# A change to a kernel

A Trainium2 kernel in Tile for eight cores. Each change is traced through the code before it is run; then its result is given, and at the end why.

## The inputs

From the reference program:

~~~python
kernel_name = 'mk_decoder_postln_d1_seqx_r8_08af9e'
~~~

The reference program's inputs, by name, type and shape, before any split over the cores:

~~~text
x: bfloat16 [2, 256, 512]
ctx_4096: bfloat16 [2, 512, 512]
L0_attn_A_log: bfloat16 [512, 16]
L0_attn_D: bfloat16 [512]
L0_attn_x_proj_w: bfloat16 [48, 512]
L0_attn_dt_proj_w: bfloat16 [512, 16]
L0_attn_dt_proj_b: bfloat16 [512]
L0_xattn_Wq: bfloat16 [512, 4096]
L0_xattn_Wk: bfloat16 [512, 1024]
L0_xattn_Wv: bfloat16 [512, 1024]
L0_xattn_Wo: bfloat16 [4096, 512]
L0_xattn_q_norm_w: bfloat16 [128]
L0_xattn_k_norm_w: bfloat16 [128]
L0_ffn_W_gate: bfloat16 [512, 8]
L0_ffn_b_gate: bfloat16 [8]
L0_ffn_W_e: bfloat16 [8, 512, 512]
L0_ffn_b_e: bfloat16 [8, 512]
~~~

## The kernel

This version passes the check below.

~~~python
from concourse import mybir
import concourse.bass as bass
BF = mybir.dt.bfloat16
FH = mybir.dt.float16
F32 = mybir.dt.float32
U32 = mybir.dt.uint32
I32 = mybir.dt.int32
ET = mybir.EngineType
ACT = mybir.ActivationFunctionType
ALU = mybir.AluOpType
RG = [list(range(8))]
def input_shard_spec():
    quad = ("core_b", "hbm")
    return {
        "x": ("core_a", None, None),
        "ctx_4096": ("core_a", None, None),
        "L0_attn_A_log": (quad, None),
        "L0_attn_D": (quad,),
        "L0_attn_dt_proj_w": (quad, None),
        "L0_attn_dt_proj_b": (quad,),
        "L0_xattn_Wq": (None, quad),
        "L0_xattn_Wk": (None, quad),
        "L0_xattn_Wv": (None, quad),
        "L0_xattn_Wo": (quad, None),
    }
BANK = 2048
LIMIT = 3600.0
class Pinned:
    def __init__(self, tc, engine):
        self.tc, self.engine, self.pinning = tc, engine, True
    def __getattr__(self, name):
        fn = getattr(self.engine, name)
        def call(*args, **kwargs):
            if not self.pinning:
                return fn(*args, **kwargs)
            return self.tc.keep_in_program_order(fn(*args, **kwargs))
        return call
def kernel(tc, ins, outs):
    nc = tc.nc
    V, S, P, T, SY = (Pinned(tc, e) for e in (nc.vector, nc.scalar, nc.gpsimd, nc.tensor, nc.sync))
    with tc.sbuf_pool(name="cst", bufs=1) as cst, tc.sbuf_pool(name="wrk", bufs=2) as wrk, \
            tc.psum_pool(name="ps", bufs=1) as ps:
        def bank(name, first, n=1, shape=(128, 512), dt=F32):
            return ps.tile(list(shape), dt, name=name, tag="bank%d_%d" % (first, n), bufs=n, offset=first * BANK)
        def misc(name, shape=(128, 512), dt=F32):
            return bank(name, 6, 2, shape, dt)
        def sb(shape, dt, name, tag=None):
            return cst.tile(list(shape), dt, name=name, tag=tag or name, bufs=1)
        def flat(ap):
            return ap.rearrange("p a b -> p (a b)")
        def after(dma, ins_):
            tc.add_manual_dep(dma.ins, ins_.ins.name,
                              mybir.DependencyInfo(mybir.DependencyClass.Sync, mybir.DependencyReason.DATA),
                              reason="load order")
        nc.scalar.preload_act_table_set("natural_log_exp_and_others")
        x_sb = sb([128, 2, 512], BF, "x_sb")
        for t in range(2):
            SY.dma_start(out=x_sb[:, t], in_=ins["x"][0, t * 128:(t + 1) * 128, :])
        xpw = sb([48, 512], BF, "xpw")
        SY.dma_start(out=xpw[:], in_=ins["L0_attn_x_proj_w"][:, :])
        dtw = sb([128, 16], BF, "dtw")
        S.dma_start(out=dtw[:], in_=ins["L0_attn_dt_proj_w"][:, :])
        alog = sb([128, 16], BF, "alog")
        S.dma_start(out=alog[:], in_=ins["L0_attn_A_log"][:, :])
        dtb = sb([1, 128], BF, "dtb")
        S.dma_start(out=dtb[:], in_=ins["L0_attn_dt_proj_b"][:].unsqueeze(0))
        dvec = sb([128, 1], BF, "dvec")
        SY.dma_start(out=dvec[:], in_=ins["L0_attn_D"][:].unsqueeze(1))
        qnw = sb([128, 1], BF, "qnw")
        SY.dma_start(out=qnw[:], in_=ins["L0_xattn_q_norm_w"][:].unsqueeze(1))
        knw = sb([128, 1], BF, "knw")
        SY.dma_start(out=knw[:], in_=ins["L0_xattn_k_norm_w"][:].unsqueeze(1))
        ctx = sb([128, 4, 512], BF, "ctx")
        SY.dma_start(out=ctx[:], in_=ins["ctx_4096"][0].rearrange("(t p) d -> p t d", p=128))
        wk = sb([128, 4, 256], BF, "wk")
        SY.dma_start(out=wk[:], in_=ins["L0_xattn_Wk"].rearrange("(k p) c -> p k c", p=128))
        wv = sb([128, 4, 256], BF, "wv")
        SY.dma_start(out=wv[:], in_=ins["L0_xattn_Wv"].rearrange("(k p) c -> p k c", p=128))
        wq = sb([128, 4, 1024], BF, "wq")
        SY.dma_start(out=wq[:], in_=ins["L0_xattn_Wq"].rearrange("(k p) c -> p k c", p=128))
        wo = sb([128, 8, 512], BF, "wo")
        wg = sb([128, 4, 8], BF, "wg")
        bg = sb([1, 8], BF, "bg")
        be = sb([8, 512], BF, "be")
        we = sb([128, 8, 4, 512], BF, "we")
        def load_expert(e, dep=None):
            d = SY.dma_start(out=we[:, e], in_=ins["L0_ffn_W_e"][e].rearrange("(k p) h -> p k h", p=128))
            if dep is not None:
                after(d, dep)
        load_expert(0)
        load_expert(1)
        onesb = sb([128, 256], BF, "onesb")
        V.memset(onesb[:], 1.0)
        eps5 = sb([128, 1], F32, "eps5")
        V.memset(eps5[:], 1e-5)
        kep = sb([128, 1], F32, "kep")
        V.memset(kep[:], 128e-6)
        kel = sb([128, 1], F32, "kel")
        V.memset(kel[:], 128e-11)
        quart = sb([1, 128], BF, "quart")
        V.memset(quart[:], 0.25)
        qep = sb([4, 1], F32, "qep")
        V.memset(qep[:], 1e-11)
        ident = sb([128, 128], BF, "ident")
        P.memset(ident[:], 1.0)
        P.affine_select(out=ident[:], in_=ident[:], pattern=[[-1, 128]], compare_op=ALU.is_equal,
                        fill=0.0, base=0, channel_multiplier=1)
        e1 = sb([128, 128, 16], FH, "e1")
        for c in range(4):
            P.tensor_copy(e1[:, c * 32:(c + 1) * 32, :],
                          ident[:, c * 32:(c + 1) * 32].unsqueeze(2).to_broadcast([128, 32, 16]))
        da = [sb([128, 8, 130], F32, "da%d" % c) for c in range(2)]
        ub = [[sb([128, 8, 130], FH, "ub%d%d" % (hf, c)) for c in range(2)] for hf in range(2)]
        for c in range(2):
            P.memset(da[c][:, :, 0:2], 0.0)
            P.memset(ub[0][c][:, :, 0:2], 0.0)
            P.memset(ub[1][c][:, :, 0:1], 0.0)
        fold = sb([128, 256], FH, "fold")
        P.memset(fold[:], 1.0)
        P.affine_select(out=fold[:], in_=fold[:], pattern=[[-16, 256]], compare_op=ALU.is_ge,
                        fill=0.0, base=2048, channel_multiplier=1)
        P.affine_select(out=fold[:], in_=fold[:], pattern=[[16, 256]], compare_op=ALU.is_ge,
                        fill=0.0, base=15 - 2048, channel_multiplier=-1)
        def warm(n, first, cols=256):
            w_ps = bank("warm", first, 1, (128, cols))
            for _ in range(n):
                T.matmul(w_ps[:], lhsT=onesb[:, 0:128], rhs=onesb[:, 0:cols], start=True, stop=True)
        warm(8, 5)
        pid = nc.vector.partition_id()
        identh = sb([128, 128], FH, "identh")
        V.tensor_copy(identh[:], ident[:])
        amat = sb([128, 16], F32, "amat")
        S.activation(amat[:], alog[:], ACT.Exp)
        amh = sb([128, 16], FH, "amh")
        S.mul(amh[:], amat[:], -1.0)
        ea = sb([128, 128, 16], FH, "ea")
        def build_ea(eng, c):
            eng.tensor_tensor(ea[:, c * 32:(c + 1) * 32, :],
                              identh[:, c * 32:(c + 1) * 32].unsqueeze(2).to_broadcast([128, 32, 16]),
                              amh[:].unsqueeze(1).to_broadcast([128, 32, 16]), ALU.mult)
        xT_ps = bank("xT_ps", 0, 1, (128, 4, 256), BF)
        xT = sb([128, 4, 256], BF, "xT")
        def turn_x(t):
            for k in range(4):
                T.transpose(xT_ps[:, k, t * 128:(t + 1) * 128], x_sb[:, t, k * 128:(k + 1) * 128], ident[:])
        def take_x(t):
            V.tensor_copy(xT[:, :, t * 128:(t + 1) * 128], xT_ps[:, :, t * 128:(t + 1) * 128])
        dtwT_ps = bank("dtwT_ps", 2, 1, (16, 128), BF)
        dtwT = sb([16, 128], BF, "dtwT")
        w2_ps = bank("w2_ps", 3, 1, (128, 4, 128))
        w2 = sb([128, 4, 128], FH, "w2")
        wp_ps = misc("wp_ps", (128, 4, 48), BF)
        turn_x(0)
        T.transpose(dtwT_ps[:], dtw[:], ident[:])
        S.copy(dtwT[:], dtwT_ps[:])
        turn_x(1)
        take_x(0)
        for k in range(4):
            T.matmul(w2_ps[:, k, :], lhsT=xpw[0:16, k * 128:(k + 1) * 128], rhs=dtwT[:], start=True, stop=True)
        S.copy(w2[:], w2_ps[:])
        take_x(1)
        for k in range(4):
            T.transpose(wp_ps[:, k, :], xpw[:, k * 128:(k + 1) * 128], ident[0:48, 0:48])
        wB = sb([128, 4, 8, 16], BF, "wB")
        wC = sb([128, 4, 8, 16], BF, "wC")
        V.tensor_copy(wB[:], wp_ps[:, :, 16:32].unsqueeze(2).to_broadcast([128, 4, 8, 16]))
        z_ps = bank("z_ps", 5, 1, (128, 256))
        for k in range(4):
            T.matmul(z_ps[:], lhsT=w2[:, k, :], rhs=xT[:, k, :], start=k == 0, stop=False)
        T.matmul(z_ps[:], lhsT=dtb[:], rhs=onesb[0:1, :], start=False, stop=True)
        xo = sb([128, 256], BF, "xo")
        V.tensor_copy(xo[:], xT[:, bass.ds(pid % 4, 1), :].rearrange("p a f -> p (a f)"))
        build_ea(V, 0)
        build_ea(V, 1)
        V.tensor_copy(wC[:], wp_ps[:, :, 32:48].unsqueeze(2).to_broadcast([128, 4, 8, 16]))
        za = sb([128, 256], F32, "za")
        dt = sb([128, 256], FH, "dt")
        u = sb([128, 256], FH, "u")
        def steps(hf):
            r = slice(hf * 128, hf * 128 + 128)
            S.activation(za[:, r], z_ps[:, r], ACT.Abs)
            S.activation(za[:, r], za[:, r], ACT.Exp, scale=-1.0)
            S.activation(za[:, r], za[:, r], ACT.Ln, bias=1.0)
        def steps_v(hf):
            r = slice(hf * 128, hf * 128 + 128)
            V.scalar_tensor_tensor(dt[:, r], z_ps[:, r], 0.0, za[:, r], ALU.max, ALU.add)
            V.tensor_tensor(u[:, r], dt[:, r], xo[:, r], ALU.mult)
        bc_ps = bank("bc_ps", 4, 1, (128, 2, 256))
        def project_bc(i, w):
            for k in range(4):
                T.matmul(bc_ps[:, i, :], lhsT=w[:, k].rearrange("p a b -> p (a b)"), rhs=xT[:, k, :],
                         start=k == 0, stop=k == 3)
        bcs = sb([128, 2, 256], FH, "bcs")
        steps(0)
        project_bc(0, wB)
        project_bc(1, wC)
        steps_v(0)
        S.copy(bcs[:, 0], bc_ps[:, 0])
        steps(1)
        S.copy(bcs[:, 1], bc_ps[:, 1])
        tsl = [slice(hf * 128, hf * 128 + 128) for hf in range(2)]
        da_ps, ub_ps, us, h, hc, y_ps = {}, {}, {}, {}, {}, {}
        def mm_da(hf, c):
            da_ps[hf, c] = ps.tile([128, 1024], F32, name="da_ps", tag="da", bufs=1, offset=0)
            for q in range(8):
                g = c * 8 + q
                T.matmul(da_ps[hf, c][:, q * 128:(q + 1) * 128], lhsT=flat(ea[:, g * 8:(g + 1) * 8, :]),
                         rhs=dt[:, tsl[hf]], start=True, stop=True)
        def mm_ub(hf, c):
            ub_ps[hf, c] = ps.tile([128, 1024], F32, name="ub_ps", tag="ub", bufs=1, offset=2 * BANK)
            for q in range(8):
                g = c * 8 + q
                T.matmul(ub_ps[hf, c][:, q * 128:(q + 1) * 128], lhsT=flat(e1[:, g * 8:(g + 1) * 8, :]),
                         rhs=u[:, tsl[hf]], start=True, stop=True)
        def decay(hf, c):
            S.activation(da[c][:, :, 2:130], da_ps[hf, c][:].rearrange("p (a b) -> p a b", a=8), ACT.Exp)
        def us_copy(hf, c):
            us[hf, c] = wrk.tile([128, 8, 128], FH, name="us")
            S.copy(flat(us[hf, c][:]), ub_ps[hf, c][:])
        def drive(eng, hf, c, direct=False):
            if hf:
                eng.tensor_copy(ub[hf][c][:, :, 1:2], h[0, c][:, :, 129:130])
            src = ub_ps[hf, c][:].rearrange("p (a b) -> p a b", a=8) if direct else us[hf, c][:]
            eng.tensor_tensor(ub[hf][c][:, :, 2:130], src,
                              bcs[:, 0:1, tsl[hf]].to_broadcast([128, 8, 128]), ALU.mult)
        def scan(hf, c):
            h[hf, c] = sb([128, 8, 130], FH, "h%d%d" % (hf, c))
            V.tensor_tensor_scan(flat(h[hf, c][:]), flat(da[c][:]), flat(ub[hf][c][:]), 0.0, ALU.mult, ALU.add)
        def read(eng, hf, c):
            hc[hf, c] = wrk.tile([128, 8, 128], FH, name="hc")
            eng.tensor_tensor(hc[hf, c][:], h[hf, c][:, :, 2:130],
                              bcs[:, 1:2, tsl[hf]].to_broadcast([128, 8, 128]), ALU.mult)
        def mm_y(hf, c):
            if c == 0:
                y_ps[hf] = bank("y_ps", 4, 1, (128, 128))
            for q in range(8):
                g = c * 8 + q
                T.matmul(y_ps[hf][:], lhsT=fold[:, 128 - g * 8:256 - g * 8], rhs=hc[hf, c][:, q, :],
                         start=g == 0, stop=g == 15)
        d1 = sb([128, 1], F32, "d1")
        sg = [sb([128, 8, 128], FH, "sg%d" % hf) for hf in range(2)]
        def exchange1(hf):
            s_own = sb([128, 128], FH, "s_own%d" % hf)
            V.scalar_tensor_tensor(s_own[:], xo[:, tsl[hf]], d1[:], y_ps[hf][:], ALU.mult, ALU.add)
            with tc.collective(replica_groups=RG, shared_outs=[sg[hf][:]], sems=1) as cc:
                (recv,) = cc.sems
                cc.remote_dma_broadcast_einops(sg[hf][:], s_own[:], remote_sem=recv, repeat="R p f -> S p R f")
                cc.wait_inc(recv, 16, acquire=[sg[hf][:]])
        cT = sb([128, 4, 512], BF, "cT")
        cT_ps = {}
        def mm_cT(k):
            cT_ps[k] = misc("cT_ps", (128, 512), BF)
            for t in range(4):
                T.transpose(cT_ps[k][:, t * 128:(t + 1) * 128], ctx[:, t, k * 128:(k + 1) * 128], ident[:])
        def cp_cT(k):
            S.copy(cT[:, k, :], cT_ps[k][:])
        kT = sb([128, 2, 768], FH, "kT")
        ksq = sb([128, 2, 768], BF, "ksq")
        vv = sb([128, 6, 2, 129], BF, "vv")
        rk = sb([128, 6, 2], F32, "rk")
        wqk = sb([128, 1], F32, "wqk")
        gate = sb([128, 1], F32, "gate")
        for c in (2, 3):
            build_ea(P, c)
        P.tensor_tensor(wqk[:], qnw[:], knw[:], ALU.mult)
        wsq = sb([128, 1], F32, "wsq")
        P.tensor_tensor(wsq[:], wqk[:], wqk[:], ALU.mult)
        identf = sb([128, 128], F32, "identf")
        P.tensor_copy(identf[:], ident[:])
        wb = sb([128, 128], F32, "wb")
        P.tensor_copy(wb[:], wsq[:].to_broadcast([128, 128]))
        zrow = sb([1, 258], BF, "zrow")
        P.memset(zrow[:], 0.0)
        mch = sb([128, 1], FH, "mch")
        P.memset(mch[:], 1.0 / 512)
        mcb = sb([128, 1], BF, "mcb")
        P.memset(mcb[:], 1.0 / 512)
        mean1 = sb([128, 128], FH, "mean1")
        P.memset(mean1[:], 1.0 / 512)
        mean1b = sb([128, 128], BF, "mean1b")
        P.memset(mean1b[:], 1.0 / 512)
        qcol = sb([128, 7], BF, "qcol")
        P.memset(qcol[:], 0.0)
        P.memset(qcol[:, 3:4], 1.0 / 128)
        qrow = sb([4, 4, 128], FH, "qrow")
        P.memset(qrow[:], 1.0)
        P.affine_select(out=qrow[:], in_=qrow[:], pattern=[[-1, 4], [0, 128]], compare_op=ALU.is_equal,
                        fill=0.0, base=0, channel_multiplier=1)
        erow = sb([8, 4, 2, 64], BF, "erow")
        P.memset(erow[:], 1.0)
        P.affine_select(out=erow[:], in_=erow[:], pattern=[[-2, 4], [-1, 2], [0, 64]], compare_op=ALU.is_equal,
                        fill=0.0, base=0, channel_multiplier=1)
        sel = sb([128, 2, 2, 2, 16], FH, "sel")
        P.memset(sel[:], 0.0)
        idv = identh[:].rearrange("p (b r t) -> p b r t", b=2, r=4)
        selv = sb([128, 2, 16], FH, "selv")
        P.tensor_add(selv[:], idv[:, :, 0], idv[:, :, 1])
        P.tensor_add(selv[:], selv[:], idv[:, :, 2])
        for hh in range(2):
            P.tensor_add(sel[:, hh, :, hh, :], selv[:], idv[:, :, 3])
        stk = sb([128, 64], FH, "stk")
        P.tensor_add(stk[:], identh[:, 0:64], identh[:, 64:128])
        iota = sb([128, 8], F32, "iota")
        for e in range(8):
            P.memset(iota[:, e:e + 1], float(e))
        for j in range(2):
            P.memset(vv[:, :, j, 128:129], 1.0)
        def warmer(n):
            warm(n, 5)
        def scale_keys(i0, i1, r, bias):
            ks = misc("ks_ps", (128, i1 - i0, 2))
            for i in range(i0, i1):
                for j in range(2):
                    T.matmul(ks[:, i - i0, j:j + 1], lhsT=ksq[:, j, i * 128:(i + 1) * 128],
                             rhs=qcol[:, 3:4], start=True, stop=True)
            S.activation(r[:], ks[:], ACT.Ln, scale=128.0, bias=bias)
            S.activation(rk[:, i0:i1], r[:], ACT.Exp, scale=-0.5, bias=gate[:])
        s4, ssq, xc, vr = {}, {}, {}, {}
        def arrive(hf):
            s4[hf] = sb([128, 4, 128], FH, "s4_%d" % hf)
            cp = V.tensor_copy(s4[hf][:], sg[hf][:, bass.ds((pid // 4) * 4, 4), :])
            return cp
        def mm_mean(hf):
            mu_ps = misc("mu_ps", (128, 128))
            for k in range(4):
                T.matmul(mu_ps[:], lhsT=mean1[:], rhs=s4[hf][:, k, :], start=k == 0, stop=k == 3)
            mu = wrk.tile([128, 128], FH, name="mu")
            S.copy(mu[:], mu_ps[:])
            return mu
        def centre(hf, mu):
            xc[hf] = sb([128, 4, 128], FH, "xc%d" % hf)
            V.tensor_tensor(xc[hf][:], s4[hf][:], mu[:].unsqueeze(1).to_broadcast([128, 4, 128]), ALU.subtract)
            ssq[hf] = wrk.tile([128, 4, 128], BF, name="ssq")
        def mm_k(j):
            k_ps = misc("k_ps")
            for k in range(4):
                T.matmul(k_ps[:], lhsT=wk[:, k, j * 128:(j + 1) * 128], rhs=cT[:, k, :], start=k == 0, stop=k == 3)
            S.copy(kT[:, j, 0:512], k_ps[:])
        v_ps = {}
        def mm_v(t):
            v_ps[t] = misc("v_ps", (128, 2, 128))
            for k in range(4):
                T.matmul(flat(v_ps[t][:]), lhsT=cT[:, k, t * 128:(t + 1) * 128], rhs=wv[:, k, :],
                         start=k == 0, stop=k == 3)
            S.copy(vv[:, t, :, 0:128], v_ps[t][:])
        mm_ub(0, 0)
        mm_da(0, 0)
        decay(0, 0)
        unsafe = sb([1, 1], I32, "unsafe")
        wm_ps = misc("wm_ps", (128, 128))
        T.matmul(wm_ps[:], lhsT=wb[:], rhs=identf[:], start=True, stop=True)
        wm = sb([128, 1], F32, "wm")
        drive(V, 0, 0, direct=True)
        scan(0, 0)
        steps_v(1)
        mm_da(0, 1)
        mm_ub(0, 1)
        decay(0, 1)
        us_copy(0, 1)
        mm_cT(0)
        cp_cT(0)
        mm_ub(1, 0)
        read(P, 0, 0)
        drive(V, 0, 1)
        mm_da(1, 0)
        us_copy(1, 0)
        scan(0, 1)
        drive(P, 1, 0)
        mm_ub(1, 1)
        decay(1, 0)
        us_copy(1, 1)
        mm_y(0, 0)
        mm_cT(1)
        read(V, 0, 1)
        mm_y(0, 1)
        drive(V, 1, 1)
        V.tensor_scalar_add(d1[:], dvec[:], 1.0)
        mm_da(1, 1)
        exchange1(0)
        decay(1, 1)
        cp_cT(1)
        mm_cT(2)
        cp_cT(2)
        mm_cT(3)
        cp_cT(3)
        V.reduce_max(wm[:], wm_ps[:], axis=mybir.AxisListType.X)
        scan(1, 0)
        mm_k(0)
        mm_k(1)
        P.tensor_tensor(ksq[:, 0, 0:512], kT[:, 0, 0:512], kT[:, 0, 0:512], ALU.mult)
        mm_v(0)
        mm_v(1)
        cp0 = arrive(0)
        d = SY.dma_start(out=wo[:], in_=ins["L0_xattn_Wo"].rearrange("(h p) c -> p h c", p=128))
        after(d, cp0)
        load_expert(2)
        scan(1, 1)
        read(P, 1, 0)
        mu0 = mm_mean(0)
        P.tensor_tensor(ksq[:, 1, 0:512], kT[:, 1, 0:512], kT[:, 1, 0:512], ALU.mult)
        mm_v(2)
        mm_v(3)
        centre(0, mu0)
        qh = sb([128, 2, 2, 4, 128], FH, "qh")
        q_ps, qs, qsq, var_ps = {}, {}, {}, {}
        def mm_q(hf, j, heads=range(4)):
            if heads[0] == 0:
                q_ps[j] = misc("q_ps", (128, 4, 128))
            for hh in heads:
                for k in range(4):
                    T.matmul(q_ps[j][:, hh, :], lhsT=wq[:, k, (4 * j + hh) * 128:(4 * j + hh + 1) * 128],
                             rhs=xc[hf][:, k, :], start=k == 0, stop=k == 3)
        def mm_var(hf):
            ps_ = misc("var_ps", (128, 256))
            for k in range(4):
                T.matmul(ps_[0:1, 0:128], lhsT=mcb[:], rhs=ssq[hf][:, k, :], start=k == 0, stop=k == 3)
            for k in range(4):
                T.matmul(ps_[:, 128:129], lhsT=ssq[hf][:, k, :], rhs=mcb[:], start=k == 0, stop=k == 3)
            var_ps[hf] = ps_
        def take_var(hf):
            vr[hf] = sb([1, 128], BF, "vr%d" % hf)
            V.tensor_scalar_mul(vr[hf][:], var_ps[hf][0:1, 0:128], 1e-6)
            ke = sb([128, 1], F32, "ke%d" % hf)
            V.tensor_scalar(ke[:], var_ps[hf][:, 128:129], 128e-6, 128e-11, ALU.mult, ALU.add)
            rs = sb([128, 1], F32, "rs%d" % hf)
            S.activation(rs[:], var_ps[hf][:, 128:129], ACT.Ln, bias=eps5[:])
            S.activation(rs[:], rs[:], ACT.Exp, scale=-0.5)
            return ke, rs
        def square_q(j):
            qsq[j] = wrk.tile([128, 4, 128], BF, name="qsq")
            S.activation(qsq[j][:], q_ps[j][:], ACT.Square)
        def take_q(j):
            qs[j] = wrk.tile([128, 4, 128], FH, name="qs")
            V.tensor_scalar_mul(qs[j][:], q_ps[j][:], wqk[:])
        rq = {}
        def mm_qn(hf, j):
            qn_ps = misc("qn_ps", (4, 128))
            for hh in range(4):
                T.matmul(qn_ps[:], lhsT=qcol[:, 3 - hh:7 - hh], rhs=qsq[j][:, hh, :], start=hh == 0, stop=False)
            T.matmul(qn_ps[:], lhsT=onesb[0:1, 0:4], rhs=vr[hf][:], start=False, stop=True)
            qn = wrk.tile([4, 128], F32, name="qn")
            S.activation(qn[:], qn_ps[:], ACT.Ln, bias=qep[:])
            rq[j] = wrk.tile([4, 128], FH, name="rq")
            S.activation(rq[j][:], qn[:], ACT.Exp, scale=-0.5)
        def norm_q(hf, j):
            rq_ps = misc("rq_ps", (128, 4, 128))
            for hh in range(4):
                T.matmul(rq_ps[:, hh, :], lhsT=qrow[:, hh, :], rhs=rq[j][:], start=True, stop=True)
            V.tensor_tensor(qh[:, hf, j], qs[j][:], rq_ps[:], ALU.mult)
        def latent_k(hf):
            off = 512 + hf * 128
            k_ps = misc("kl_ps", (128, 2, 128))
            for j in range(2):
                for k in range(4):
                    T.matmul(k_ps[:, j, :], lhsT=wk[:, k, j * 128:(j + 1) * 128], rhs=xc[hf][:, k, :],
                             start=k == 0, stop=k == 3)
            V.tensor_copy(kT[:, :, off:off + 128], k_ps[:])
            V.tensor_tensor(ksq[:, :, off:off + 128], kT[:, :, off:off + 128], kT[:, :, off:off + 128], ALU.mult)
        def latent_v(hf, rs):
            vl_ps = misc("vl_ps", (128, 2, 128))
            for k in range(4):
                T.matmul(flat(vl_ps[:]), lhsT=xc[hf][:, k, :], rhs=wv[:, k, :], start=k == 0, stop=k == 3)
            V.tensor_scalar_mul(vv[:, 4 + hf, :, 0:128], vl_ps[:], rs[:])
        def latent_scale(hf, ke):
            rl = wrk.tile([128, 1, 2], F32, name="rl")
            scale_keys(4 + hf, 5 + hf, rl, ke[:])
        oT = sb([128, 2, 8, 128], FH, "oT")
        o_ps, pts = {}, {}
        def mm_s(hf, j, i):
            s_ps = bank("s_ps", 0, 2)
            T.matmul(s_ps[:], lhsT=kT[:, j, i * 128:(i + 1) * 128],
                     rhs=qh[:, hf, j].rearrange("p a b -> p (a b)"), start=True, stop=True)
            pt = wrk.tile([128, 4, 128], BF, name="pt", bufs=4)
            S.activation(flat(pt[:]), s_ps[:], ACT.Exp, scale=rk[:, i, j:j + 1])
            pts[hf, j, i] = pt
        def mm_o(hf, j, i):
            if i == 0:
                o_ps[hf, j] = ps.tile([128, 2, 512], F32, name="o_ps", tag="o%d" % j, bufs=1,
                                      offset=(2 + 2 * j) * BANK)
                for a in range(2):
                    T.matmul(o_ps[hf, j][:, a, 0:258], lhsT=zrow[:, 0:128], rhs=zrow[:], start=True, stop=False)
            for hh in range(4):
                o = o_ps[hf, j][:, hh // 2, (hh % 2) * 129:(hh % 2) * 129 + 129]
                T.matmul(o, lhsT=pts[hf, j, i][:, hh, :], rhs=vv[:, i, j, :], start=False, stop=i == 5 and hh % 2 == 1)
        def attend(seq):
            prev = None
            for cur in seq:
                mm_s(*cur)
                if prev is not None:
                    mm_o(*prev)
                prev = cur
            return prev
        on = {}
        def normalise(hf, j):
            o = o_ps[hf, j][:, :, 0:258].rearrange("p a (b c) -> p a b c", b=2)
            rd = wrk.tile([128, 2, 2, 1], F32, name="rd")
            V.reciprocal(rd[:], o[:, :, :, 128:129])
            on[hf, j] = wrk.tile([128, 2, 2, 128], FH, name="on")
            for a in range(2):
                V.tensor_tensor(on[hf, j][:, a], o[:, a, :, 0:128], rd[:, a].to_broadcast([128, 2, 128]), ALU.mult)
        def turn(hf, j):
            t_ps = misc("oT_ps", (128, 4, 128), FH)
            for hh in range(4):
                T.transpose(t_ps[:, hh, :], on[hf, j][:, hh // 2, hh % 2, :], identh[:])
            V.tensor_copy(oT[:, hf, 4 * j:4 * j + 4, :], t_ps[:])
        part = sb([128, 2, 512], FH, "part")
        w_ps = {}
        def project(hf, j):
            if j == 0:
                w_ps[hf] = misc("w_ps")
            for hq in range(4 * j, 4 * j + 4):
                T.matmul(w_ps[hf][:], lhsT=oT[:, hf, hq, :], rhs=wo[:, hq, :], start=hq == 0, stop=hq == 7)
        S.activation(ssq[0][:], xc[0][:], ACT.Square)
        read(V, 1, 1)
        mm_y(1, 0)
        mm_q(0, 0, range(0, 2))
        mm_y(1, 1)
        exchange1(1)
        mm_q(0, 0, range(2, 4))
        square_q(0)
        mm_q(0, 1)
        take_q(0)
        V.tensor_scalar(gate[:], wm[:], LIMIT / 128, -1e4, ALU.is_gt, ALU.mult)
        V.tensor_scalar(unsafe[:], wm[0:1, :], LIMIT / 128, None, ALU.is_gt)
        mm_var(0)
        square_q(1)
        ke0, rs0 = take_var(0)
        mm_qn(0, 0)
        take_q(1)
        norm_q(0, 0)
        rt = sb([128, 4, 2], F32, "rt")
        scale_keys(0, 4, rt, kep[:])
        uns = nc.values_load(unsafe[:], engines=(ET.PE, ET.Activation, ET.DVE), min_val=0, max_val=1)
        mm_s(0, 0, 0)
        mm_qn(0, 1)
        cp1 = arrive(1)
        for e in range(3, 8):
            load_expert(e, cp1 if e == 3 else None)
        SY.dma_start(out=wg[:], in_=ins["L0_ffn_W_gate"].rearrange("(k p) e -> p k e", p=128))
        SY.dma_start(out=bg[:], in_=ins["L0_ffn_b_gate"][:].unsqueeze(0))
        SY.dma_start(out=be[:], in_=ins["L0_ffn_b_e"][:, :])
        norm_q(0, 1)
        mm_s(0, 0, 1)
        mm_o(0, 0, 0)
        mu1 = mm_mean(1)
        centre(1, mu1)
        V.tensor_tensor(ssq[1][:], xc[1][:], xc[1][:], ALU.mult)
        mm_s(0, 0, 2)
        mm_o(0, 0, 1)
        mm_q(1, 0)
        mm_s(0, 0, 3)
        mm_o(0, 0, 2)
        square_q(0)
        take_q(0)
        mm_q(1, 1)
        mm_s(0, 1, 0)
        mm_o(0, 0, 3)
        mm_s(0, 1, 1)
        mm_o(0, 1, 0)
        mm_var(1)
        ke1, rs1 = take_var(1)
        square_q(1)
        take_q(1)
        mm_qn(1, 0)
        mm_s(0, 1, 2)
        mm_o(0, 1, 1)
        latent_k(0)
        mm_s(0, 1, 3)
        mm_o(0, 1, 2)
        norm_q(1, 0)
        latent_v(0, rs0)
        mm_qn(1, 1)
        latent_scale(0, ke0)
        mm_s(0, 0, 4)
        mm_o(0, 1, 3)
        latent_k(1)
        norm_q(1, 1)
        mm_s(0, 1, 4)
        mm_o(0, 0, 4)
        latent_v(1, rs1)
        latent_scale(1, ke1)
        mm_s(0, 0, 5)
        mm_o(0, 1, 4)
        mm_s(0, 1, 5)
        mm_o(0, 0, 5)
        mm_s(1, 0, 0)
        mm_o(0, 1, 5)
        normalise(0, 0)
        mm_s(1, 0, 1)
        mm_o(1, 0, 0)
        normalise(0, 1)
        turn(0, 0)
        mm_s(1, 0, 2)
        mm_o(1, 0, 1)
        turn(0, 1)
        mm_s(1, 0, 3)
        mm_o(1, 0, 2)
        project(0, 0)
        mm_s(1, 0, 4)
        mm_o(1, 0, 3)
        project(0, 1)
        V.tensor_copy(part[:, 0, :], w_ps[0][:])
        mm_s(1, 0, 5)
        mm_o(1, 0, 4)
        mm_s(1, 1, 0)
        mm_o(1, 0, 5)
        normalise(1, 0)
        mm_s(1, 1, 1)
        mm_o(1, 1, 0)
        own = sb([128, 4, 2, 2, 16], FH, "own")
        for hf in range(2):
            V.tensor_copy(own[:, :, :, hf, :],
                          sg[hf][:].rearrange("p (b k) t -> p k b t", b=2)[:, :, :, bass.ds(pid * 16, 16)])
        turn(1, 0)
        mm_s(1, 1, 2)
        mm_o(1, 1, 1)
        def layer_norm(src, out, name, pieces=1):
            st = sb([64, 6], F32, "st_" + name)
            V.bn_stats(st[:], src[:])
            mv = sb([64, 2], F32, "mv_" + name)
            V.bn_aggr(mv[:], st[:])
            r = sb([64, 1], F32, "r_" + name)
            S.activation(r[:], mv[:, 1:2], ACT.Ln, bias=eps5[0:64, :])
            S.activation(r[:], r[:], ACT.Exp, scale=-0.5)
            n = 512 // pieces
            for i in range(pieces):
                V.tensor_scalar(out[:, i * n:(i + 1) * n], src[:, i * n:(i + 1) * n], mv[:, 0:1], r[:],
                                ALU.subtract, ALU.mult)
        xr_ps = misc("xr_ps", (64, 512), FH)
        for k in range(4):
            T.transpose(xr_ps[:, k * 128:(k + 1) * 128], own[:, k].rearrange("p a b c -> p (a b c)"), identh[:])
        xr = sb([64, 512], FH, "xr")
        layer_norm(xr_ps, xr, "r")
        mm_s(1, 1, 3)
        mm_o(1, 1, 2)
        mm_s(1, 1, 4)
        mm_o(1, 1, 3)
        project(1, 0)
        mm_s(1, 1, 5)
        mm_o(1, 1, 4)
        mm_o(1, 1, 5)
        normalise(1, 1)
        turn(1, 1)
        project(1, 1)
        S.copy(part[:, 1, :], w_ps[1][:])
        for e in (V, S, T):
            e.pinning = False
        with tc.If(uns > 0):
            for j in range(2):
                rkb = sb([128, 768], F32, "rkb%d" % j, "ea")
                for a, b in ((0, 512), (512, 768)):
                    kk_ps = misc("kk_ps")
                    T.matmul(kk_ps[:, 0:b - a], lhsT=mean1b[:], rhs=ksq[:, j, a:b], start=True, stop=a == 0)
                    if a:
                        for hf in range(2):
                            T.matmul(kk_ps[:, hf * 128:hf * 128 + 128], lhsT=quart[:], rhs=vr[hf][:],
                                     start=False, stop=True)
                    S.activation(rkb[:, a:b], kk_ps[:, 0:b - a], ACT.Ln, scale=512.0, bias=kel[:] if a else kep[:])
                S.activation(rkb[:], rkb[:], ACT.Exp, scale=-0.5)
                kh = sb([128, 768], FH, "kh%d" % j, "xT")
                V.tensor_tensor(kh[:], kT[:, j, :], rkb[:], ALU.mult)
                for hq in range(4):
                    for t in range(2):
                        tag = "%d%d%d" % (j, hq, t)
                        f_ps = ps.tile([128, 1024], F32, name="fs_ps", tag="da", bufs=1, offset=0)
                        for a, b in ((0, 512), (512, 768)):
                            T.matmul(f_ps[:, a:b], lhsT=qh[:, t, j, hq, :], rhs=kh[:, a:b], start=True, stop=True)
                        nm = wrk.tile([128, 1], F32, name="nm")
                        V.reduce_max(nm[:], f_ps[:, 0:768], axis=mybir.AxisListType.X, negate=True)
                        pq = sb([128, 768], F32, "pq" + tag, "e1")
                        dn = wrk.tile([128, 1], F32, name="dn")
                        S.activation(pq[:], f_ps[:, 0:768], ACT.Exp, bias=nm[:], accum_out=dn[:])
                        V.reciprocal(dn[:], dn[:])
                        pb = sb([128, 768], BF, "pb" + tag, "x_sb")
                        V.tensor_scalar_mul(pb[:], pq[:], dn[:])
                        pT_ps = misc("pT_ps", (128, 768), BF)
                        for i in range(6):
                            T.transpose(pT_ps[:, i * 128:(i + 1) * 128], pb[:, i * 128:(i + 1) * 128], ident[:])
                        pT = sb([128, 768], BF, "pT" + tag, "da0")
                        V.tensor_copy(pT[:], pT_ps[:])
                        fo_ps = misc("fo_ps", (128, 128))
                        for i in range(6):
                            T.matmul(fo_ps[:], lhsT=vv[:, i, j, 0:128], rhs=pT[:, i * 128:(i + 1) * 128],
                                     start=i == 0, stop=i == 5)
                        V.tensor_copy(oT[:, t, 4 * j + hq, :], fo_ps[:])
            for hf in range(2):
                for j in range(2):
                    project(hf, j)
                V.tensor_copy(part[:, hf, :], w_ps[hf][:])
        for e in (V, S, T):
            e.pinning = True
        rec = sb([128, 2, 512], FH, "rec")
        with tc.collective(replica_groups=RG, shared_outs=[rec[:]], sems=1) as cc:
            (recv,) = cc.sems
            cc.remote_dma_broadcast_einops(rec[:], part[:], remote_sem=recv, rearrange="R (S t) h f -> S (R t) h f")
            cc.wait_inc(recv, 16, acquire=[rec[:]])
        f_ps = [bank("f_ps%d" % j, j) for j in range(4)]
        for j in range(4):
            T.matmul(f_ps[j][:], lhsT=erow[:, j].rearrange("p a b -> p (a b)"), rhs=be[:], start=True, stop=False)
        t_ps = bank("t_ps", 5, 1, (64, 512))
        T.matmul(t_ps[:], lhsT=identh[0:64, 0:64], rhs=xr[:], start=True, stop=False)
        warm(2, 4)
        for t in range(2):
            T.matmul(t_ps[:], lhsT=sel[:, t].rearrange("p a b c -> p (a b c)"), rhs=rec[:, t, :],
                     start=False, stop=t == 1)
        x2 = sb([64, 512], FH, "x2")
        layer_norm(t_ps, x2, "a", 2)
        warm(9, 4)
        x2T_ps = misc("x2T_ps", (128, 4, 64), FH)
        for k in range(4):
            T.transpose(x2T_ps[:, k, :], x2[:, k * 128:(k + 1) * 128], identh[0:64, 0:64])
        x2T = sb([128, 4, 2, 64], FH, "x2T")
        V.tensor_copy(x2T[:], x2T_ps[:].unsqueeze(2).to_broadcast([128, 4, 2, 64]))
        lg_ps = misc("lg_ps", (128, 8))
        for k in range(4):
            T.matmul(lg_ps[:], lhsT=flat(x2T[:, k]), rhs=wg[:, k, :], start=k == 0, stop=False)
        T.matmul(lg_ps[:], lhsT=onesb[0:1, 0:128], rhs=bg[:], start=False, stop=True)
        lg = sb([128, 8], F32, "lg")
        V.tensor_copy(lg[:], lg_ps[:])
        top = sb([128, 8], F32, "top")
        ti = sb([128, 8], U32, "ti")
        V.max(top[:], lg[:])
        V.max_index(ti[:], top[:], lg[:])
        tf = sb([128, 2], F32, "tf")
        V.tensor_copy(tf[:], ti[:, 0:2])
        m1 = sb([128, 8], F32, "m1")
        V.tensor_scalar(m1[:], iota[:], tf[:, 0:1], 0.5, ALU.is_equal, ALU.mult)
        m2 = sb([128, 8], F32, "m2")
        V.tensor_scalar(m2[:], iota[:], tf[:, 1:2], 0.5, ALU.is_equal, ALU.mult)
        mj = sb([128, 4], F32, "mj")
        for c in range(2):
            r = slice(64 * c, 64 * c + 64)
            V.tensor_tensor(mj[r, :], m1[r, c:8:2], m2[r, c:8:2], ALU.add)
        fa = sb([128, 4, 512], FH, "fa")
        r_ps = bank("r_ps", 5, 1, (64, 512))
        for j in range(4):
            for k in range(4):
                for c in range(2):
                    T.matmul(f_ps[j][64 * c:64 * c + 64, :], lhsT=x2T[:, k, c, :], rhs=we[:, 2 * j + c, k, :],
                             start=False, stop=k == 3)
            if j == 3:
                V.tensor_scalar(fa[:, j, 0:256], f_ps[j][:, 0:256], 0.0, mj[:, j:j + 1], ALU.max, ALU.mult)
                S.activation(fa[:, j, 256:512], f_ps[j][:, 256:512], ACT.Relu, scale=mj[:, j:j + 1])
            elif j == 1:
                V.tensor_scalar(fa[:, j, :], f_ps[j][:], 0.0, mj[:, j:j + 1], ALU.max, ALU.mult)
            else:
                S.activation(fa[:, j, :], f_ps[j][:], ACT.Relu, scale=mj[:, j:j + 1])
        T.matmul(r_ps[:], lhsT=identh[0:64, 0:64], rhs=x2[:], start=True, stop=False)
        for j in range(4):
            T.matmul(r_ps[:], lhsT=stk[:], rhs=fa[:, j, :], start=False, stop=j == 3)
        o = sb([64, 512], BF, "o")
        layer_norm(r_ps, o, "b")
        gat = sb([128, 4, 512], BF, "gat")
        with tc.collective(replica_groups=RG, shared_outs=[gat[:]], sems=1) as cc:
            (recv,) = cc.sems
            cc.remote_dma_broadcast_einops(gat[:], o[:], remote_sem=recv, repeat="R (h t) f -> S (R t) h f",
                                           sizes={"h": 4})
            cc.wait_inc(recv, 16, acquire=[gat[:]])
        SY.dma_start(out=outs[0].rearrange("b (h p) d -> p (b h) d", p=128), in_=gat[:])
~~~

## The check

Each version is built for the chip and then run in the instruction-level simulator with its race detector on. The run must end, and the outputs must be finite and agree with the reference within bounds. A version can fail by a data race, a semaphore race, a deadlock, NaN or inf, wrong values, a read of memory that it has not written, or a refusal by the build. The simulator fills memory that was never written with NaN and refuses most reads of bytes that still belong to an earlier tile. Tile gives a tile its slot at its first write; tiles of one tag take their slots in the order in which the code first writes them, while other ready work may be reordered; a deadlock over slots is found when the kernel is built.

## Change 1, to the kernel above

~~~diff
--- before.py
+++ after.py
@@ -197,7 +197,6 @@
         steps_v(0)
         S.copy(bcs[:, 0], bc_ps[:, 0])
         steps(1)
-        S.copy(bcs[:, 1], bc_ps[:, 1])
         tsl = [slice(hf * 128, hf * 128 + 128) for hf in range(2)]
         da_ps, ub_ps, us, h, hc, y_ps = {}, {}, {}, {}, {}, {}
         def mm_da(hf, c):
@@ -320,8 +319,10 @@
             s4[hf] = sb([128, 4, 128], FH, "s4_%d" % hf)
             cp = V.tensor_copy(s4[hf][:], sg[hf][:, bass.ds((pid // 4) * 4, 4), :])
             return cp
+        def small(name, shape, off):
+            return ps.tile(list(shape), F32, name=name, tag="small%d" % off, bufs=1, offset=4 * BANK + off)
         def mm_mean(hf):
-            mu_ps = misc("mu_ps", (128, 128))
+            mu_ps = small("mu_ps", (128, 128), 1024) if hf else misc("mu_ps", (128, 128))
             for k in range(4):
                 T.matmul(mu_ps[:], lhsT=mean1[:], rhs=s4[hf][:, k, :], start=k == 0, stop=k == 3)
             mu = wrk.tile([128, 128], FH, name="mu")
@@ -346,61 +347,61 @@
         mm_ub(0, 0)
         mm_da(0, 0)
         decay(0, 0)
+        S.copy(bcs[:, 1], bc_ps[:, 1])
         unsafe = sb([1, 1], I32, "unsafe")
         wm_ps = misc("wm_ps", (128, 128))
         T.matmul(wm_ps[:], lhsT=wb[:], rhs=identf[:], start=True, stop=True)
         wm = sb([128, 1], F32, "wm")
         drive(V, 0, 0, direct=True)
+        steps_v(1)
         scan(0, 0)
-        steps_v(1)
+        mm_ub(0, 1)
         mm_da(0, 1)
-        mm_ub(0, 1)
+        us_copy(0, 1)
         decay(0, 1)
-        us_copy(0, 1)
         mm_cT(0)
-        cp_cT(0)
         mm_ub(1, 0)
         read(P, 0, 0)
         drive(V, 0, 1)
+        us_copy(1, 0)
         mm_da(1, 0)
-        us_copy(1, 0)
+        cp_cT(0)
         scan(0, 1)
         drive(P, 1, 0)
         mm_ub(1, 1)
+        us_copy(1, 1)
         decay(1, 0)
-        us_copy(1, 1)
         mm_y(0, 0)
-        mm_cT(1)
         read(V, 0, 1)
         mm_y(0, 1)
         drive(V, 1, 1)
         V.tensor_scalar_add(d1[:], dvec[:], 1.0)
+        V.reduce_max(wm[:], wm_ps[:], axis=mybir.AxisListType.X)
+        exchange1(0)
+        mm_cT(1)
         mm_da(1, 1)
-        exchange1(0)
         decay(1, 1)
         cp_cT(1)
         mm_cT(2)
         cp_cT(2)
         mm_cT(3)
         cp_cT(3)
-        V.reduce_max(wm[:], wm_ps[:], axis=mybir.AxisListType.X)
         scan(1, 0)
+        read(P, 1, 0)
         mm_k(0)
+        cp0 = arrive(0)
+        mu0 = mm_mean(0)
         mm_k(1)
         P.tensor_tensor(ksq[:, 0, 0:512], kT[:, 0, 0:512], kT[:, 0, 0:512], ALU.mult)
-        mm_v(0)
-        mm_v(1)
-        cp0 = arrive(0)
+        P.tensor_tensor(ksq[:, 1, 0:512], kT[:, 1, 0:512], kT[:, 1, 0:512], ALU.mult)
+        scan(1, 1)
+        mm_y(1, 0)
+        for t in range(4):
+            mm_v(t)
+        centre(0, mu0)
         d = SY.dma_start(out=wo[:], in_=ins["L0_xattn_Wo"].rearrange("(h p) c -> p h c", p=128))
         after(d, cp0)
         load_expert(2)
-        scan(1, 1)
-        read(P, 1, 0)
-        mu0 = mm_mean(0)
-        P.tensor_tensor(ksq[:, 1, 0:512], kT[:, 1, 0:512], kT[:, 1, 0:512], ALU.mult)
-        mm_v(2)
-        mm_v(3)
-        centre(0, mu0)
         qh = sb([128, 2, 2, 4, 128], FH, "qh")
         q_ps, qs, qsq, var_ps = {}, {}, {}, {}
         def mm_q(hf, j, heads=range(4)):
@@ -411,7 +412,7 @@
                     T.matmul(q_ps[j][:, hh, :], lhsT=wq[:, k, (4 * j + hh) * 128:(4 * j + hh + 1) * 128],
                              rhs=xc[hf][:, k, :], start=k == 0, stop=k == 3)
         def mm_var(hf):
-            ps_ = misc("var_ps", (128, 256))
+            ps_ = small("var_ps", (128, 256), 0)
             for k in range(4):
                 T.matmul(ps_[0:1, 0:128], lhsT=mcb[:], rhs=ssq[hf][:, k, :], start=k == 0, stop=k == 3)
             for k in range(4):
@@ -422,10 +423,12 @@
             V.tensor_scalar_mul(vr[hf][:], var_ps[hf][0:1, 0:128], 1e-6)
             ke = sb([128, 1], F32, "ke%d" % hf)
             V.tensor_scalar(ke[:], var_ps[hf][:, 128:129], 128e-6, 128e-11, ALU.mult, ALU.add)
+            return ke
+        def latent_rs(hf, ke):
             rs = sb([128, 1], F32, "rs%d" % hf)
-            S.activation(rs[:], var_ps[hf][:, 128:129], ACT.Ln, bias=eps5[:])
+            S.activation(rs[:], ke[:], ACT.Ln, scale=1 / 128e-6)
             S.activation(rs[:], rs[:], ACT.Exp, scale=-0.5)
-            return ke, rs
+            return rs
         def square_q(j):
             qsq[j] = wrk.tile([128, 4, 128], BF, name="qsq")
             S.activation(qsq[j][:], q_ps[j][:], ACT.Square)
@@ -433,8 +436,8 @@
             qs[j] = wrk.tile([128, 4, 128], FH, name="qs")
             V.tensor_scalar_mul(qs[j][:], q_ps[j][:], wqk[:])
         rq = {}
-        def mm_qn(hf, j):
-            qn_ps = misc("qn_ps", (4, 128))
+        def mm_qn(hf, j, where=None):
+            qn_ps = where or misc("qn_ps", (4, 128))
             for hh in range(4):
                 T.matmul(qn_ps[:], lhsT=qcol[:, 3 - hh:7 - hh], rhs=qsq[j][:, hh, :], start=hh == 0, stop=False)
             T.matmul(qn_ps[:], lhsT=onesb[0:1, 0:4], rhs=vr[hf][:], start=False, stop=True)
@@ -442,8 +445,8 @@
             S.activation(qn[:], qn_ps[:], ACT.Ln, bias=qep[:])
             rq[j] = wrk.tile([4, 128], FH, name="rq")
             S.activation(rq[j][:], qn[:], ACT.Exp, scale=-0.5)
-        def norm_q(hf, j):
-            rq_ps = misc("rq_ps", (128, 4, 128))
+        def norm_q(hf, j, where=None):
+            rq_ps = where or misc("rq_ps", (128, 4, 128))
             for hh in range(4):
                 T.matmul(rq_ps[:, hh, :], lhsT=qrow[:, hh, :], rhs=rq[j][:], start=True, stop=True)
             V.tensor_tensor(qh[:, hf, j], qs[j][:], rq_ps[:], ALU.mult)
@@ -512,72 +515,76 @@
                 T.matmul(w_ps[hf][:], lhsT=oT[:, hf, hq, :], rhs=wo[:, hq, :], start=hq == 0, stop=hq == 7)
         S.activation(ssq[0][:], xc[0][:], ACT.Square)
         read(V, 1, 1)
-        mm_y(1, 0)
         mm_q(0, 0, range(0, 2))
         mm_y(1, 1)
         exchange1(1)
         mm_q(0, 0, range(2, 4))
         square_q(0)
+        mm_var(0)
         mm_q(0, 1)
         take_q(0)
-        V.tensor_scalar(gate[:], wm[:], LIMIT / 128, -1e4, ALU.is_gt, ALU.mult)
-        V.tensor_scalar(unsafe[:], wm[0:1, :], LIMIT / 128, None, ALU.is_gt)
-        mm_var(0)
+        ke0 = take_var(0)
+        mm_qn(0, 0, small("qn_ps", (4, 128), 1536))
         square_q(1)
-        ke0, rs0 = take_var(0)
-        mm_qn(0, 0)
-        take_q(1)
-        norm_q(0, 0)
-        rt = sb([128, 4, 2], F32, "rt")
-        scale_keys(0, 4, rt, kep[:])
-        uns = nc.values_load(unsafe[:], engines=(ET.PE, ET.Activation, ET.DVE), min_val=0, max_val=1)
-        mm_s(0, 0, 0)
-        mm_qn(0, 1)
         cp1 = arrive(1)
         for e in range(3, 8):
             load_expert(e, cp1 if e == 3 else None)
         SY.dma_start(out=wg[:], in_=ins["L0_ffn_W_gate"].rearrange("(k p) e -> p k e", p=128))
         SY.dma_start(out=bg[:], in_=ins["L0_ffn_b_gate"][:].unsqueeze(0))
         SY.dma_start(out=be[:], in_=ins["L0_ffn_b_e"][:, :])
-        norm_q(0, 1)
+        warmer(2)
+        mu1 = mm_mean(1)
+        take_q(1)
+        V.tensor_scalar(gate[:], wm[:], LIMIT / 128, -1e4, ALU.is_gt, ALU.mult)
+        V.tensor_scalar(unsafe[:], wm[0:1, :], LIMIT / 128, None, ALU.is_gt)
+        uns = nc.values_load(unsafe[:], engines=(ET.PE, ET.Activation, ET.DVE), min_val=0, max_val=1)
+        rt = sb([128, 4, 2], F32, "rt")
+        scale_keys(0, 4, rt, kep[:])
+        mm_qn(0, 1, small("qn_ps", (4, 128), 1536))
+        centre(1, mu1)
+        norm_q(0, 0, bank("rq0_ps", 2, 1, (128, 4, 128)))
+        mm_q(1, 0, range(0, 2))
+        mm_s(0, 0, 0)
+        V.tensor_tensor(ssq[1][:], xc[1][:], xc[1][:], ALU.mult)
+        norm_q(0, 1, bank("rq1_ps", 5, 1, (128, 4, 128)))
+        mm_q(1, 0, range(2, 4))
+        square_q(0)
         mm_s(0, 0, 1)
         mm_o(0, 0, 0)
-        mu1 = mm_mean(1)
-        centre(1, mu1)
-        V.tensor_tensor(ssq[1][:], xc[1][:], xc[1][:], ALU.mult)
+        mm_var(1)
+        take_q(0)
+        ke1 = take_var(1)
+        mm_q(1, 1, range(0, 2))
         mm_s(0, 0, 2)
         mm_o(0, 0, 1)
-        mm_q(1, 0)
+        mm_qn(1, 0, small("qn_ps", (4, 128), 1536))
+        mm_q(1, 1, range(2, 4))
         mm_s(0, 0, 3)
         mm_o(0, 0, 2)
-        square_q(0)
-        take_q(0)
-        mm_q(1, 1)
+        square_q(1)
+        take_q(1)
         mm_s(0, 1, 0)
         mm_o(0, 0, 3)
+        norm_q(1, 0)
+        mm_qn(1, 1, small("qn_ps", (4, 128), 1536))
         mm_s(0, 1, 1)
         mm_o(0, 1, 0)
-        mm_var(1)
-        ke1, rs1 = take_var(1)
-        square_q(1)
-        take_q(1)
-        mm_qn(1, 0)
+        rs0 = latent_rs(0, ke0)
+        latent_k(0)
         mm_s(0, 1, 2)
         mm_o(0, 1, 1)
-        latent_k(0)
+        norm_q(1, 1)
+        latent_v(0, rs0)
+        rs1 = latent_rs(1, ke1)
         mm_s(0, 1, 3)
         mm_o(0, 1, 2)
-        norm_q(1, 0)
-        latent_v(0, rs0)
-        mm_qn(1, 1)
+        latent_k(1)
         latent_scale(0, ke0)
         mm_s(0, 0, 4)
         mm_o(0, 1, 3)
-        latent_k(1)
-        norm_q(1, 1)
+        latent_v(1, rs1)
         mm_s(0, 1, 4)
         mm_o(0, 0, 4)
-        latent_v(1, rs1)
         latent_scale(1, ke1)
         mm_s(0, 0, 5)
         mm_o(0, 1, 4)
~~~

### Trace

1. Hunks in diff order.
 - `S.copy(bcs[:, 1], bc_ps[:, 1])` moves from after `steps(1)` to after `decay(0, 0)` (bank 4 read, `bcs`).
 - New `small` places tiles in bank 4 at byte 0, 1024 or 1536, tags `small0`, `small1024`, `small1536`. `mu_ps` of half 1 goes to 1024.
 - The scan section is reordered: `steps_v(1)`, `us_copy`, `cp_cT`, `reduce_max`, `exchange1(0)`, `arrive(0)`, `mm_mean(0)`, `mm_y(1, 0)`, `mm_v`.
 - `var_ps` goes to `small0`. `take_var` returns only `ke`, and `latent_rs` computes `rs` from `ke`.
 - `mm_qn` and `norm_q` take a `where` tile.
 - The attention prologue is reordered, with `rq0_ps` in bank 2 and `rq1_ps` in bank 5.

2. Moved `bcs` copy. The first reader of `bcs[:, 1]` is `read(P, 0, 0)`, later in the code. `drive(V, 0, 0, direct=True)` reads only `bcs[:, 0:1]`. The next tile of tag `bank4_1` is `y_ps[0]`, first written in `mm_y(0, 0)`, also later, so the slot is freed by an instruction that precedes it.

3. Can the scan section form a cycle?
 - `ub_ps` has one slot. `mm_ub(0, 1)` needs `drive(V, 0, 0)`, which precedes it. `mm_ub(1, 0)` needs `us_copy(0, 1)`, `mm_ub(1, 1)` needs `us_copy(1, 0)`; both precede.
 - `da_ps`: `mm_da(0, 1)` needs `decay(0, 0)`, `mm_da(1, 0)` needs `decay(0, 1)`, `mm_da(1, 1)` needs `decay(1, 0)`; all precede.
 - `us` has two slots. `us_copy(1, 1)` needs `drive(V, 0, 1)`, which precedes.
 - `mm_ub(1, 0)` reads `u` of half 1, written by `steps_v(1)`, now before `scan(0, 0)`.
 - `hc` has two slots: `read(P, 1, 0)` needs `mm_y(0, 0)` and `read(V, 1, 1)` needs `mm_y(0, 1)`; both precede.
 Every edge points backward in code order, so no cycle closes.

4. `misc` slots A and B: `wp_ps` A, `wm_ps` B, `cT0` A, `cT1` A again. `cT1` needs the `cp_cT(0)` of `cT0`, before `mm_cT(1)`. Then, in code order, `cT2`, `cT3`, `k0`, `mu0`, `k1`, v0 to v3, `q(0,0)`, `q(0,1)`, `ks`, `q(1,0)`, `q(1,1)`, `rq(1,0)`, `kl(0)`, `rq(1,1)`, `vl(0)`, `kl(1)`, `ks(4)`, `vl(1)`, `ks(5)`. The tight ones: `q(1,0)` needs `square_q(1)` and `take_q(1)` of half 0, both earlier; `rq(1,0)` needs `take_q(0)` of half 1, earlier; `kl(0)` needs `square_q(1)` and `take_q(1)` of half 1, earlier. The slots hold.

5. `mm_y(1, 0)` now precedes `mm_v`, and `mm_y(1, 1)` finishes the sum after half of `mm_q`. Does another start flag hit bank 4 in between? `mm_mean(0)` takes `misc` and comes earlier anyway; `mm_v` and `mm_q` are in banks 6 and 7. `mm_var(0)` comes after `mm_y(1, 1)`, and T is pinned. The partial sum survives the skill's PSUM rule that a first matmul clears the bits of its whole bank. `var_ps` covers bytes 0 to 1023, over `y_ps[1]` at 0 to 511, so it must wait for `s_own`, which `exchange1(1)` issues earlier.

6. Groups inside bank 4. The order is `mm_var(0)`, `mm_qn(0, 0)`, `mm_mean(1)`, `mm_qn(0, 1)`, `mm_var(1)`, `mm_qn(1, 0)`, `mm_qn(1, 1)`. Each group ends before the next starts, by pinning. A start clears bits, not data, so `var_ps` stays readable. Sizes: 256 × 4 = 1024, 128 × 4 = 512, 512; ranges 0–1023, 1024–1535, 1536–2047 are disjoint and inside the bank.

7. Can an engine read one small tile while TensorE writes another? `take_var(0)` reads `var_ps` on V; the first four matmuls of `mm_qn(0, 0)` need `qsq[0]`, not `vr[0]`. Only the fifth needs `vr[0]`, and `ke` is read after `vr`. By bytes alone, these accesses would be unordered and share bank 4, quadrant 0. The same shape appears with S reading `qn_ps` against `mm_mean(1)`, and S copying `mu_ps` against `mm_qn(0, 1)`. The skill's PSUM page makes such a pair a collision, so ordering has to come from bank-level tracking, which Tile provides. Whether that reaches across two placed tiles is not printed. If it does, each read is issued before the conflicting write in code order, so serialising adds only backward edges. This stays the open risk.

8. Does `o_ps[0, 1]` at banks 4 and 5 meet a live small tile? Its first write is `mm_o(0, 1, 0)`. The last small tile, `qn_ps` of `mm_qn(1, 1)`, stands just before `mm_s(0, 1, 1)`, and its reader Ln is issued in `mm_qn`. `rq1_ps` in bank 5 is read by `norm_q(0, 1)` far earlier. `rq0_ps` in bank 2 is read by `norm_q(0, 0)` before `mm_o(0, 0, 0)` opens `o_ps[0, 0]`. `ub_ps` left bank 2 at `us_copy(1, 1)`. No small tile follows the opening, so the zeroed accumulation is not disturbed.

9. Two-slot `wrk` tiles and dict entries. `qsq[0]` of half 1 follows `mm_qn(0, 0)`; `qsq[1]` of half 1 follows `mm_qn(0, 1)`. `qs[0]` of half 1 follows `norm_q(0, 0)`, and `qs[1]` follows `norm_q(0, 1)`. `rq[0]` is rewritten in `mm_qn(1, 0)`, after `norm_q(0, 0)`. `vr[1]` is written by `take_var(1)` before `mm_qn(1, 0)`. Names point to the right tiles.

10. Is `rs` the same value? `ke` = 128e-6·var + 128e-11. Times 1/128e-6 gives var + 1e-5, the former bias `eps5`. `ke` is SBUF F32, legal on ScalarE.

11. First reads in attention. `rk[:, 0:4]` is written by `scale_keys(0, 4, ...)` after `gate`, before `mm_s(0, 0, 0)`. `qh[:, 0, 1]` is written before `mm_s(0, 1, 0)`, `qh[:, 1]` before half 1. Block 4 has `latent_k(0)` and `latent_scale(0, ke0)` before `mm_s(0, 0, 4)`, and `latent_v(0, rs0)` before `mm_o(0, 0, 4)`. Block 5 has its three before `mm_s(0, 0, 5)`. `uns` is loaded after `unsafe` is written.

12. `cp0` and `cp1` exist before `after` uses them. `mm_mean(1)` follows `arrive(1)`, which fills `s4[1]`; `centre(1, mu1)` follows.

13. Weighing: order, slots, accumulation bits and values all hold. The riskiest new access is the V read of `var_ps` beside the `mm_qn(0, 0)` write in bank 4; bank-level ordering by Tile is what closes it, with the last matmul's `vr[0]` as only a partial guard. Refusal of a sub-bank offset is a smaller doubt. The forecast is a pass, with a bank conflict as the main alternative.

Verdict before the run: it passes the check (chance of passing: 64 in 100).

### Result

The version was refused by the build.

~~~text
AssertionError: offset=9728 for "qn_ps" in pool "ps" must be at least 0 and a multiple of 2048, the PSUM bank size
~~~

## Trying a fix

Step 13 names it: refusal of a sub-bank offset. `small("qn_ps", (4, 128), 1536)` gives 4 × 2048 + 1536 = 9728, no multiple of 2048; `mu_ps` at 9216 is the same slip. One whole-bank tile, sliced for all three, keeps bank 4 and has Tile track its accesses together.

~~~diff
--- before.py
+++ after.py
@@ -320,6 +320,9 @@
             cp = V.tensor_copy(s4[hf][:], sg[hf][:, bass.ds((pid // 4) * 4, 4), :])
             return cp
+        smalls = {}
         def small(name, shape, off):
-            return ps.tile(list(shape), F32, name=name, tag="small%d" % off, bufs=1, offset=4 * BANK + off)
+            if not smalls:
+                smalls[0] = bank("small_ps", 4)
+            return smalls[0][0:shape[0], off // 4:off // 4 + shape[1]]
         def mm_mean(hf):
             mu_ps = small("mu_ps", (128, 128), 1024) if hf else misc("mu_ps", (128, 128))
@@ -438,5 +441,5 @@
         rq = {}
         def mm_qn(hf, j, where=None):
-            qn_ps = where or misc("qn_ps", (4, 128))
+            qn_ps = misc("qn_ps", (4, 128)) if where is None else where
             for hh in range(4):
                 T.matmul(qn_ps[:], lhsT=qcol[:, 3 - hh:7 - hh], rhs=qsq[j][:, hh, :], start=hh == 0, stop=False)
~~~

The shared tile starts at 8192, a multiple of 2048, and its slices 0:256, 256:384 and 384:512 fill 512 columns without overlap. It follows `y_ps` in tag `bank4_1`, and its last reader, the Ln of `mm_qn(1, 1)`, precedes `mm_o(0, 1, 0)`, which opens `o_ps[0, 1]`. Reused slices add only backward waits. The remaining risk is an ordering or numerical fault in the reordered prologue that the build refusal hid; a pass is more likely. Chance of passing: 83 in 100.

The patched version passed the check.

The run confirms that the patched version builds and passes the simulator check; it was not run on a chip. The patch cures the fault for the check and keeps the change's placement and order. The `where is None` edit was not tested alone, so nothing shows that it was needed.

## Why change 1 failed

A placed PSUM tile must start at a whole bank; the builder's assertion states the rule. It judges the start of a tile, not the bytes that a slice of it covers, so areas inside a bank are legal as slices of one tile.

Before the change these lines were protected by `misc`, which goes through `bank` and its `offset=first * BANK`. There `var_ps`, `qn_ps` and `mu_ps` each had a bank of their own while they were live. `mu_ps` of half 1 would have met the same refusal in `mm_mean(1)`.

On a chip. The build refuses this version, so no program exists and nothing reaches a chip.

The trace in hindsight. Step 6 fell short. It rightly counted "ranges 0–1023, 1024–1535, 1536–2047 are disjoint and inside the bank" but never asked whether a tile may start at those bytes. Step 13 is the false step: it named the true cause, "Refusal of a sub-bank offset is a smaller doubt", without any step having tested it, and forecast a pass.

The code gave a sign: every placed tile of the passing kernel starts at a whole bank, through `offset=first * BANK`, `offset=0`, `offset=2 * BANK` or `offset=(2 + 2 * j) * BANK`. `small` is the only place that adds bytes to that.

Step 7 left the collision as the open risk, and step 13 closed it with bank-level tracking across separately placed tiles, which step 7 itself had said "is not printed". In the patched version the areas are one tensor, the case in which Tile serialises accesses of different engines to one bank. The order of the `misc` tiles in step 4 and the `rs` arithmetic in step 10 recount correctly.

To carry over. When a change places PSUM tiles by explicit `offset=`, divide each offset by the 2048-byte bank size before tracing order. An area that starts inside a bank must be a slice of a tile that itself starts at a whole bank, as the builder's message and the repair show.
